# A change to a kernel

A Trainium2 kernel in raw Bass. Each change is traced through the code before it is run; then its result is given, and at the end why.

## The inputs

From the reference program:

~~~python
kernel_name = 'mk_decoder_postln_d1_seqx_r8_83a17e'
~~~

The reference program's inputs, by name, type and shape:

~~~text
x: float32 [16, 128, 128]
ctx_1024: float32 [16, 128, 128]
L0_attn_Wq: float32 [128, 128]
L0_attn_Wk: float32 [128, 128]
L0_attn_Wv: float32 [128, 128]
L0_attn_Wb: float32 [128, 4]
L0_attn_wq_conv: float32 [128, 4]
L0_attn_wk_conv: float32 [128, 4]
L0_attn_wv_conv: float32 [128, 4]
L0_attn_fir_long: float32 [4, 32, 64]
L0_attn_fir_short: float32 [4, 32, 5]
L0_attn_Wg1: float32 [144, 128]
L0_attn_bg1: float32 [128]
L0_attn_Wg2: float32 [128, 4]
L0_attn_bg2: float32 [4]
L0_attn_logit_temp: float32 [1]
L0_attn_conv_res_logit: float32 [4]
L0_attn_Wres: float32 [128, 4]
L0_attn_bres: float32 [4]
L0_attn_Wog1: float32 [136, 64]
L0_attn_bog1: float32 [64]
L0_attn_Wog2: float32 [64, 1]
L0_attn_bog2: float32 [1]
L0_attn_norm_w: float32 [32]
L0_attn_Wo: float32 [128, 128]
L0_xattn_Wq: float32 [128, 128]
L0_xattn_Wk: float32 [128, 128]
L0_xattn_Wv: float32 [128, 128]
L0_ffn_Wg: float32 [128, 8]
L0_ffn_W1: float32 [8, 128, 256]
L0_ffn_b1: float32 [8, 256]
L0_ffn_W2: float32 [8, 256, 128]
L0_ffn_b2: float32 [8, 128]
~~~

## The kernel

This version passes the check below. Parts that the changes do not touch are left out, as marked.

~~~python
from contextlib import ExitStack
import concourse.bass as bass
from concourse import mybir
F32 = mybir.dt.float32
I32 = mybir.dt.int32
ALU = mybir.AluOpType
ACT = mybir.ActivationFunctionType
AX = mybir.AxisListType
B, L, D = 16, 128, 128
H, DH = 4, 32
G = 4
NG = B // G
N = G * L
NP = B * H
GP = G * H
CH = 32
NC = L // CH
E, HID = 8, 256
NQKV = 3 * D
TAPS = 4
LONG, SHORT = 64, 5
PAD = SHORT - 1
EPS = 1e-5
FLOOR = 0.02
RSQRT_GUESS = float(0x5F3759DF)
WB = {}
# ... lines 27 to 31 left out
WB_N = _at
RB = {}
# ... lines 34 to 37 left out
RB_N = _at
CB = {}
# ... lines 40 to 43 left out
CB_N = _at
def decoder_kernel(nc, x, ctx_in, wbundle, rbundle, cbundle, ws, wog2, taps_long, w1, w2, b2, tables, decay,
                   blocks_dram, inverse_dram, out):
    stack = ExitStack()
    with stack:
        def sb(name, shape, dt=F32):
            return stack.enter_context(nc.sbuf_tensor(name, shape, dt))
        def sem(name):
            return stack.enter_context(nc.semaphore(name))
# ... lines 53 to 74 left out
        def w_of(name):
            a, b = WB[name]
            return wb[:, a:b]
        def r_of(name):
            a, b = RB[name]
            return rb[:, a:b]
        def c_of(name, i=0):
            a, _ = CB[name]
            return cb[:, a + i:a + i + 1]
# ... lines 84 to 121 left out
        def over(n, parts=128):
            for region in old:
                memory, a, size = region
                if a + n <= size:
                    region[1] += n
                    return memory[0:parts, a:a + n]
            raise AssertionError("no room")
        def over3(b, c, parts=128):
            return over(b * c, parts).rearrange("p (b c) -> p b c", b=b)
# ... lines 131 to 174 left out
        ps = [stack.enter_context(nc.psum_tensor(f"bank{i}", [128, 512], F32)) for i in range(8)]
        def bank(i, b=G):
            return ps[i][:, :].rearrange("p (b c) -> p b c", b=b)
# ... lines 178 to 204 left out
        CREDITS = {
# ... lines 206 to 213 left out
        def give_credits(eng, who):
            for n, k in CREDITS[who].items():
                eng.sem_inc(s[n], k)
        settled = {who: sem("settled_" + who) for who in ("act", "dve")}
        def settle(eng, who):
            eng.sem_inc(settled[who], 1)
        block = stack.enter_context(nc.Block())
        EARLY_LOADS, LATE_LOADS = 4, 8
        CW = 16
        CHUNKS = D // CW
# ... lines 224 to 226 left out
            def every_partition(source, a, n):
                return bass.AP(tensor=source.tensor, offset=a, ap=[[0, 128], [1, n]])
# ... lines 229 to 267 left out
            def load_xt(g):
                sp.wait_ge(s["xat_ps"], g)
                sp.dma_start(xt, x[bass.ds(g * G, G)].rearrange("b t c -> t b c")).then_inc(xt_in, 16)
            def load_x(g):
                sp.wait_ge(s["x1_ready"], g + credit["x1_ready"])
                sp.dma_start(xa, x[bass.ds(g * G, G)].rearrange("b t c -> t b c")).then_inc(xa_in, 16)
            def load_ctx(g):
                sp.wait_ge(s["ct_ps"], g)
                sp.dma_start(c_g, ctx_in[bass.ds(g * G, G)].rearrange("b t c -> t b c")).then_inc(ctx_loaded, 16)
            def store(g):
                sp.wait_ge(s["fin_ready"], g + 1 + credit["fin_ready"])
                sp.dma_start(out[bass.ds(g * G, G)].rearrange("b t c -> t b c"), fin).then_inc(stored, 16)
# ... lines 280 to 332 left out
        def _(pe):
            give_credits(pe, "pe")
            def transposes(dst, source, rows=128):
                for b in range(G):
                    last = pe.transpose(ps[dst][0:rows, b * L:(b + 1) * L], source[:, b, :], ident[:, :])
                return last
            pe.wait_ge(s["ident_ready"], 1)
            pe.wait_ge(pool_step, 13)
            def x_transposed(g):
                pe.wait_ge(x_in, 16 * (g + 1))
                pe.wait_ge(s["kb_c"], g - 1 + credit["kb_c"])
                transposes(0, x_g).then_inc(s["xt_ps"], 1)
            def project(g, b):
                pe.wait_ge(s["xc_ready"], g + 1)
                pe.wait_ge(s["proj_free"], g * G + b - 1 + credit["proj_free"])
                pr = ps[1 + b % 2]
                for k in range(TAPS):
                    first = PAD - TAPS + 1 + k
                    pe.matmul(pr[:, 0:NQKV], xc_pad[:, b, first:first + L], wtap[:, k, :],
                              start=(k == 0), stop=(k == TAPS - 1))
                pe.matmul(pr[:, NQKV:NQKV + 2 * H], xc_pad[:, b, PAD:PAD + L], w_of("gates"),
                          start=True, stop=True).then_inc(s["proj_ready"], 1)
            def q_transposed(g, x_before):
                pe.wait_ge(s["silu_ready"], (g + 1) * G)
                if x_before:
                    pe.wait_ge(s["xc_ready"], g + 2)
                transposes(0, qkv_g[:, :, 0:D]).then_inc(s["q_ps"], 1)
            def v_reversed(g):
                pe.matmul(bank(3), flip[:, :], qkv_g[:, :, 2 * D:3 * D], start=True, stop=True
                          ).then_inc(s["vrev_ps"], 1)
            def keys_transposed(g):
                pe.wait_ge(s["k_ready"], g + 1)
                pe.wait_ge(s["vrev_kept"], g + 1)
                transposes(3, kh_g).then_inc(s["kh_ps"], 1)
                pe.wait_ge(s["kb_ready"], g + 1)
                pe.wait_ge(s["q_c"], g + 1)
                transposes(0, kb_g).then_inc(s["kb_ps"], 1)
            def products(g, r):
                pe.wait_ge(s["kb_c"], g + 1 + credit["kb_c"])
                pe.wait_ge(s["kh_cready"], g + 1)
                for h in range(H):
                    pe.wait_ge(s["gram_kept"], g * 2 * H + r * H + h + 1 - H + credit["gram_kept"])
                    for b in (2 * r, 2 * r + 1):
                        last = pe.matmul(ps[4 + h][:, (b % 2) * 2 * L:(b % 2 + 1) * 2 * L], kh_c[:, h, b, :],
                                         kq_c[:, b, :, :].rearrange("p k t -> p (k t)"), start=True, stop=True)
                    last.then_inc(s["gram_ps"], 1)
            def project_step(g, more):
                project(g, 0)
                keys_transposed(g - 1)
                project(g, 1)
                project(g, 2)
                products(g - 1, 0)
                project(g, 3)
                products(g - 1, 1)
                if more:
                    x_transposed(g + 1)
                q_transposed(g, more)
                v_reversed(g)
# ... lines 391 to 442 left out
            def xat(g):
                pe.wait_ge(xt_in, 16 * (g + 1))
                pe.wait_ge(s["onc_ready"], g + credit["onc_ready"])
                transposes(0, xt).then_inc(s["xat_ps"], 1)
            def source_gate(g):
                pe.wait_ge(s["xac_ready"], g + 1)
                pe.wait_ge(s["x1_ready"], g + credit["x1_ready"])
                pe.matmul(ps[1][:, :], w_of("g1"), xa_c.rearrange("p b t -> p (b t)"), start=True, stop=False)
                pe.wait_ge(s["st_ready"], g + 1)
                transposes(0, st, 32).then_inc(s["st_ps"], 1)
                pe.wait_ge(s["stc_ready"], g + 1)
                pe.matmul(ps[1][:, :], ws_sb[:, 0:D], st_c, start=False, stop=True).then_inc(s["h1_ps"], 1)
            def source_logits(g):
                pe.wait_ge(s["h1_ready"], g + 1)
                for b in range(G):
                    last = pe.matmul(ps[0][:, b * 4:b * 4 + 4], h1[:, b * L:(b + 1) * L], w_of("g2"),
                                     start=True, stop=True)
                last.then_inc(s["logit_ps"], 1)
                pe.matmul(ps[1][0:64, :], w_of("og1"), xa_c.rearrange("p b t -> p (b t)"), start=True, stop=False)
            def output_gate(g):
                pe.wait_ge(s["ostats_ready"], g + 1 + credit["ostats_ready"])
                pe.wait_ge(s["st2v_ready"], g + 1)
                transposes(0, st2, 32).then_inc(s["st2_ps"], 1)
                pe.wait_ge(s["st2c_ready"], g + 1)
                pe.matmul(ps[1][0:64, :], ws_sb[:, D:D + 64], st2_c, start=False, stop=True).then_inc(s["h2_ps"], 1)
            def output_z(g):
                pe.wait_ge(s["h2_ready"], g + 1)
                for b in range(G):
                    last = pe.matmul(ps[0][:, b:b + 1], h2[:, b * L:(b + 1) * L], wog2_sb[:, :], start=True, stop=True)
                last.then_inc(s["z_ps"], 1)
            def ont(g):
                pe.wait_ge(s["on_ready"], g + 1)
                transposes(0, on_g).then_inc(s["ont_ps"], 1)
            def wo(g):
                pe.wait_ge(s["onc_ready"], g + 1 + credit["onc_ready"])
                for b in range(G):
                    last = pe.matmul(bank(1)[:, b, :], on_c[:, b, :], wo_n[:, :], start=True, stop=True)
                last.then_inc(s["wo_ps"], 1)
            def ct(g):
                pe.wait_ge(ctx_loaded, 16 * (g + 1))
                pe.wait_ge(s["x2_ready"], g + credit["x2_ready"])
                transposes(2, c_g).then_inc(s["ct_ps"], 1)
            def values(g):
                pe.wait_ge(s["cc_ready"], g + 1)
                for b in range(G):
                    last = pe.matmul(bank(2)[:, b, :], c_c[:, b, :], w_of("xv"), start=True, stop=True)
                last.then_inc(s["vh_ps"], 1)
            def keys(g):
                pe.wait_ge(s["vh_ready"], g + 1)
                pe.wait_ge(s["sum_started"], g + credit["sum_started"])
                pe.matmul(ps[2][:, :], w_of("xk"), c_c.rearrange("p b t -> p (b t)"), start=True, stop=True)
                pe.matmul(ps[3][:, :], w_of("xkr"), c_c.rearrange("p b t -> p (b t)"),
                          start=True, stop=True).then_inc(s["k_rot_ps"], 1)
            def x1t(g):
                pe.wait_ge(s["x1_ready"], g + 1 + credit["x1_ready"])
                pe.wait_ge(s["kr_ready"], g + 1)
                transposes(2, x1).then_inc(s["x1t_ps"], 1)
            def queries(g):
                pe.wait_ge(s["x1c_ready"], g + 1)
                pe.matmul(ps[2][:, :], w_of("xq"), x1_c.rearrange("p b t -> p (b t)"), start=True, stop=True)
                pe.matmul(ps[3][:, :], w_of("xqr"), x1_c.rearrange("p b t -> p (b t)"),
                          start=True, stop=True).then_inc(s["qx_ps"], 1)
            def scores(g):
                pe.wait_ge(s["qr_ready"], g + 1)
                for b in range(G):
                    last = pe.matmul(bank(3)[:, b, :], kr[:, b, :], qr[:, b, :], start=True, stop=True)
                last.then_inc(s["sc_ps"], 1)
            def attend(g):
                pe.wait_ge(s["sct_ready"], g + 1)
                for b in range(G):
                    last = pe.matmul(bank(2)[:, b, :], sc_t[:, b, :], vh[:, b, :], start=True, stop=True)
                last.then_inc(s["att_ps"], 1)
            def x2t(g):
                pe.wait_ge(s["x2_ready"], g + 1 + credit["x2_ready"])
                transposes(3, x2).then_inc(s["x2t_ps"], 1)
            def route(g):
                pe.wait_ge(s["x2c_ready"], g + 1)
                for b in range(G):
                    last = pe.matmul(ps[3][:, b * E:(b + 1) * E], x2_c[:, b, :], w_of("route"), start=True, stop=True)
                last.then_inc(s["route_ps"], 1)
            def second_biases(g):
                pe.wait_ge(s["score_ready"], g + 1)
                for b in range(G):
                    last = pe.transpose(ps[3][0:E, b * L:(b + 1) * L], score[:, b, :], ident[:, :])
                last.then_inc(s["scoret_ps"], 1)
                pe.wait_ge(s["scoret_ready"], g + 1)
                for b in range(G):
                    last = pe.matmul(bank(3)[:, b, :], sct[:, b * L:(b + 1) * L], b2_sb[:, :], start=True, stop=True)
                last.then_inc(s["binit_ps"], 1)
            def hidden(g, e):
                for half in range(2):
                    pe.wait_ge(s["hid_ready"], g * 2 * E + 2 * e + half - 1 + credit["hid_ready"])
                    pe.matmul(ps[4 + half][:, :], w1_sb[:, e, half * 128:half * 128 + 128],
                              x2_c.rearrange("p b t -> p (b t)"), start=True, stop=True).then_inc(s["hid_ps"], 1)
            def result(g, e):
                pe.wait_ge(s["hid_ready"], g * 2 * E + 2 * e + 2 + credit["hid_ready"])
                pe.wait_ge(s["y_added"], g * E + e - 1 + credit["y_added"])
                for b in range(G):
                    for half in range(2):
                        last = pe.matmul(bank(6 + e % 2)[:, b, :], hid[:, e % 2, half, b * L:(b + 1) * L],
                                         w2_sb[:, e, half, :], start=(half == 0), stop=(half == 1))
                last.then_inc(s["y_ps"], 1)
            pe.wait_ge(s["fir_kept"], CHUNKS)
            pe.wait_ge(w_late, 16 * LATE_LOADS)
            ct(0)
            xat(0)
            values(0)
            keys(0)
            pe.wait_ge(inverse_in, 16 * NC)
            pe.wait_ge(s["gram_kept"], 2 * H * NG + credit["gram_kept"])
            def solve_block(n, g):
                at = n * NG + g
                rows = slice(CH * n, CH * n + CH)
                if at >= 2:
                    pe.wait_ge(s["u_ready"], at - 1)
                for r in range(GP):
                    last = pe.matmul(ps[6 + at % 2][rows, r * DH:(r + 1) * DH], inv_t[rows, GP * g + r, :],
                                     vb[rows, GP * g + r, :], start=True, stop=True)
                last.then_inc(s["d_ps"], 1)
            def apply_solved(n, g):
                m = (n - 1) * NG + g
                rows = slice(CH * n, CH * n + CH)
                pe.wait_ge(s["u_ready"], m + 1)
                if m >= 2:
                    pe.wait_ge(s["r_ready"], m - 1)
                for r in range(GP):
                    last = pe.matmul(ps[4 + m % 2][rows, r * DH:(r + 1) * DH],
                                     as_t[0:CH * n, GP * g + r, 0, rows], u[0:CH * n, GP * g + r, :],
                                     start=True, stop=True)
                last.then_inc(s["a_ps"], 1)
            for g in range(NG):
                solve_block(0, g)
            for m in range((NC - 1) * NG + 1):
                if m < (NC - 1) * NG:
                    apply_solved(m // NG + 1, m % NG)
                if m:
                    pe.wait_ge(s["r_ready"], m)
                    solve_block((m - 1) // NG + 1, (m - 1) % NG)
            for g in range(NG + 1):
                if g < NG:
                    pe.wait_ge(s["u_ready"], (NC - 1) * NG + g + 1)
                    if g < 2:
                        pe.wait_ge(s["r_ready"], (NC - 1) * NG)
                    else:
                        pe.wait_ge(s["oc_ready"], g - 1)
                    for r in range(GP):
                        last = pe.matmul(ps[4 + g % 2][r % H * DH:r % H * DH + DH, r // H * L:(r // H + 1) * L],
                                         u[:, GP * g + r, :], as_t[:, GP * g + r, 1, :], start=True, stop=True)
                    last.then_inc(s["o_ps"], 1)
                if g:
                    pe.wait_ge(s["oc_ready"], g)
                    if g < 3:
                        pe.wait_ge(s["u_ready"], NC * NG)
                    else:
                        pe.wait_ge(s["delta_ready"], g - 2)
                    transposes(6 + (g - 1) % 2, o_c[:, g - 1, :, :]).then_inc(s["ot_ps"], 1)
            pe.wait_ge(s["delta_ready"], NG)
            source_gate(0)
            source_logits(0)
            output_gate(0)
            output_z(0)
            ont(0)
            wo(0)
            def step(g, experts_left):
                p, q = g - 1, g - 2
                x1t(p)
                xat(g)
                queries(p)
                source_gate(g)
                if experts_left:
                    result(q, 5)
                source_logits(g)
                if experts_left:
                    hidden(q, 7)
                scores(p)
                if experts_left:
                    result(q, 6)
                attend(p)
                if experts_left:
                    result(q, 7)
                x2t(p)
                route(p)
                hidden(p, 0)
                hidden(p, 1)
                result(p, 0)
                second_biases(p)
                ct(g)
                hidden(p, 2)
                values(g)
                result(p, 1)
                output_gate(g)
                hidden(p, 3)
                keys(g)
                output_z(g)
                result(p, 2)
                hidden(p, 4)
                result(p, 3)
                ont(g)
                hidden(p, 5)
                wo(g)
                result(p, 4)
                hidden(p, 6)
            step(1, False)
            with pe.Fori(2, NG) as g:
                step(g, True)
            p, q = NG - 1, NG - 2
            x1t(p)
            queries(p)
            result(q, 5)
            hidden(q, 7)
            scores(p)
            result(q, 6)
            attend(p)
            result(q, 7)
            x2t(p)
            route(p)
            hidden(p, 0)
            hidden(p, 1)
            result(p, 0)
            second_biases(p)
            for e in range(2, E):
                hidden(p, e)
                result(p, e - 1)
            result(p, E - 1)
        @block.scalar
        def _(act):
            give_credits(act, "act")
            def toeplitz(k):
                source = bass.AP(tensor=taps_long.tensor, offset=k * CW * (2 * L - 1),
                                 ap=[[1, 128], [2 * L - 1, CW], [1, L]])
                act.dma_start(toep[:, k % 2, :, :], source).then_inc(toep_in[k % 2], 16)
            act.wait_ge(pool_step, 13)
            def xc_columns(g):
                act.wait_ge(s["xt_ps"], g + 1)
                act.wait_ge(s["proj_ready"], G * g + credit["proj_ready"])
                act.activation(xc_pad[:, :, PAD:], bank(0), ACT.Copy).then_inc(s["xc_ready"], 1)
            def activate(g, b):
                act.wait_ge(s["vb_ready"], g + credit["vb_ready"])
                act.wait_ge(s["v_kept"], g + credit["v_kept"])
                act.wait_ge(s["q_ps"], g + credit["q_ps"])
                act.wait_ge(s["proj_ready"], g * G + b + 1 + credit["proj_ready"])
                pr = ps[1 + b % 2]
                act.activation(qkv_g[:, b, :], pr[:, 0:NQKV], ACT.Silu).then_inc(s["silu_ready"], 1)
                act.activation(graw[:, b, :], pr[:, NQKV:NQKV + 2 * H], ACT.Copy).then_inc(s["proj_free"], 1)
            def square_qk(g):
                act.wait_ge(s["silu_ready"], (g + 1) * G)
                act.wait_ge(s["k_ready"], g)
                act.activation(sq_g[:, 0:2 * G, :].rearrange("p (b k) c -> p b (k c)", b=G), qkv_g[:, :, 0:2 * D],
                               ACT.Square).then_inc(s["sq_ready"], 1)
            def gate_tanh(g):
                act.wait_ge(s["zsum_ready"], g + 1)
                act.activation(gtmp[:, :, :], graw[:, :, :], ACT.Tanh, scale=0.5).then_inc(s["tanh_ready"], 1)
            def keep_q_v(g):
                act.wait_ge(s["q_ps"], g + 1 + credit["q_ps"])
                act.wait_ge(s["gram_ps"], g * 2 * H + credit["gram_ps"])
                act.activation(kq_c[:, :, 1, :], bank(0), ACT.Copy).then_inc(s["q_c"], 1)
                act.wait_ge(s["vrev_ps"], g + 1)
                settle(act, "act")
                act.activation(src[:, bass.ds(g * G, G), 2, :], bank(3), ACT.Copy).then_inc(s["vrev_kept"], 1)
            def keep_keys(g):
                act.wait_ge(s["kh_ps"], g + 1 + credit["kh_ps"])
                for h in range(H):
                    rows = slice(DH * h, DH * h + DH)
                    last = act.activation(kh_c[rows, h, :, :], ps[3][rows, :].rearrange("p (b t) -> p b t", b=G),
                                          ACT.Copy)
                last.then_inc(s["kh_cready"], 1)
                act.wait_ge(s["kb_ps"], g + 1 + credit["kb_ps"])
                act.activation(kq_c[:, :, 0, :], bank(0), ACT.Copy).then_inc(s["kb_c"], 1)
            def project_step(g, more):
                activate(g, 0)
                keep_keys(g - 1)
                for b in range(1, G):
                    activate(g, b)
                square_qk(g)
                if more:
                    xc_columns(g + 1)
                gate_tanh(g)
                keep_q_v(g)
            xc_columns(0)
            for b in range(G):
                activate(0, b)
            toeplitz(0)
            toeplitz(1)
            act.wait_ge(s["silu_ready"], G)
            act.activation(sq_g[:, 0:2 * G, :].rearrange("p (b k) c -> p b (k c)", b=G), qkv_g[:, :, 0:2 * D],
                           ACT.Square).then_inc(s["sq_ready"], 1)
            xc_columns(1)
            gate_tanh(0)
            keep_q_v(0)
            with act.Fori(1, NG - 1) as g:
                project_step(g, True)
            project_step(NG - 1, False)
            keep_keys(NG - 1)
            def x_columns(g):
                act.wait_ge(s["xat_ps"], g + 1)
                act.wait_ge(s["z_ps"], g + credit["z_ps"])
                act.activation(xa_c, bank(0), ACT.Copy).then_inc(s["xac_ready"], 1)
            def source_gate(g):
                act.wait_ge(s["st_ps"], g + 1 + credit["st_ps"])
                act.activation(st_c, ps[0][0:32, :], ACT.Copy).then_inc(s["stc_ready"], 1)
                act.wait_ge(s["h1_ps"], g + 1)
                act.activation(h1, ps[1][:, :], ACT.Gelu, bias=c_of("bg1")).then_inc(s["h1_ready"], 1)
            def source_exp(g):
                act.wait_ge(s["lmax_ready"], g + 1)
                act.activation(pe4, lg, ACT.Exp).then_inc(s["exp_ready"], 1)
            def square_mixture(g):
                act.wait_ge(s["o_ready"], g + 1)
                act.activation(sq_g[:, 0:G, :], o_g, ACT.Square).then_inc(s["osq_ready"], 1)
            def output_gate(g):
                act.wait_ge(s["st2_ps"], g + 1 + credit["st2_ps"])
                act.activation(st2_c, ps[0][0:32, :], ACT.Copy).then_inc(s["st2c_ready"], 1)
                act.wait_ge(s["h2_ps"], g + 1)
                act.activation(h2, ps[1][0:64, :], ACT.Gelu, bias=cb[0:64, CB["bog1"][0]:CB["bog1"][1]]
                               ).then_inc(s["h2_ready"], 1)
            def output_tanh(g):
                act.wait_ge(s["z_ps"], g + 1 + credit["z_ps"])
                act.activation(og, ps[0][:, 0:G], ACT.Tanh, scale=0.5, bias=half_bog2[:, :]).then_inc(s["og_tanh"], 1)
            def on_columns(g):
                act.wait_ge(s["ont_ps"], g + 1)
                act.activation(on_c, bank(0), ACT.Copy).then_inc(s["onc_ready"], 1)
            def ctx_columns(g):
                act.wait_ge(s["ct_ps"], g + 1)
                act.activation(c_c, bank(2), ACT.Copy).then_inc(s["cc_ready"], 1)
            def keep_values(g):
                act.wait_ge(s["vh_ps"], g + 1)
                act.activation(vh, bank(2), ACT.Copy).then_inc(s["vh_ready"], 1)
            def x1_columns(g):
                act.wait_ge(s["x1t_ps"], g + 1)
                act.activation(x1_c, bank(2), ACT.Copy).then_inc(s["x1c_ready"], 1)
            def x2_columns(g):
                act.wait_ge(s["x2t_ps"], g + 1)
                act.activation(x2_c, bank(3), ACT.Copy).then_inc(s["x2c_ready"], 1)
            def route_exp(g):
                act.wait_ge(s["rmax_ready"], g + 1)
                act.activation(score, ex, ACT.Exp).then_inc(s["rexp_ready"], 1)
            def score_columns(g):
                act.wait_ge(s["scoret_ps"], g + 1)
                act.activation(sct, ps[3][0:E, :], ACT.Copy).then_inc(s["scoret_ready"], 1)
            def hidden(g, e):
                for half in range(2):
                    act.wait_ge(s["hid_ps"], g * 2 * E + 2 * e + half + 1)
                    if half == 0:
                        act.wait_ge(s["y_ps"], g * E + e - 1 + credit["y_ps"])
                    act.activation(hid[:, e % 2, half, :], ps[4 + half][:, :], ACT.Relu,
                                   bias=c_of("b1", 2 * e + half)).then_inc(s["hid_ready"], 1)
            act.wait_ge(s["v_kept"], NG + credit["v_kept"])
            act.wait_ge(s["k_ready"], NG)
            act.activation(sq_g[:, :, :], src[:, :, 3, :], ACT.Square).then_inc(s["ssq_ready"], 1)
            for g in range(NG + 1):
                if g < NG:
                    act.wait_ge(s["vt_ps"], g + 1)
                    if g >= 2:
                        act.wait_ge(s["short_ps"], g - 1)
                    act.activation(v_columns[g % 2][:, :, PAD:], bank(g % 2), ACT.Copy).then_inc(s["vc_ready"], 1)
                if g:
                    act.wait_ge(s["short_ps"], g)
                    act.activation(src[:, g * G - G:g * G, 0, :], bank(2 + (g - 1) % 2), ACT.Copy
                                   ).then_inc(s["short_ready"], 1)
            act.wait_ge(s["short_ready"], NG)
            act.wait_ge(s["sums_ready"], 1)
            act.activation(sq_g[:, :, :], src[:, :, 0, :], ACT.Square).then_inc(s["ssq_ready"], 1)
            for k in range(CHUNKS + 1):
                if k < CHUNKS:
                    act.wait_ge(s["fir_ps"], k + 1)
                    if k + 2 < CHUNKS:
                        toeplitz(k + 2)
                    if k >= 2:
                        act.wait_ge(s["firt_ps"], k - 1)
                    act.activation(fir_c[:, k % 2, :, :], bank(k % 2), ACT.Copy).then_inc(s["fir_c"], 1)
                if k:
                    act.wait_ge(s["firt_ps"], k)
                    act.activation(src[:, :, 1, (k - 1) * CW:k * CW].rearrange("p b c -> p c b"),
                                   bank(2 + (k - 1) % 2, CW)[:, :, 0:B], ACT.Copy).then_inc(s["fir_kept"], 1)
            ctx_columns(0)
            x_columns(0)
            keep_values(0)
            a0 = RB["temp"][0]
            act.activation(temp[:, 0:1], rb[:, a0:a0 + 1], ACT.Abs).then_inc(act_step, 1)
            act.wait_ge(act_step, 1)
            act.activation(temp[:, 1:2], temp[:, 0:1], ACT.Exp, scale=-1.0).then_inc(act_step, 1)
            act.wait_ge(act_step, 2)
            act.activation(temp[:, 2:3], temp[:, 1:2], ACT.Ln, bias=1.0).then_inc(act_step, 1)
            act.activation(static_g[:, :], r_of("static"), ACT.Tanh, scale=0.5).then_inc(act_step, 1)
            act.activation(half_bog2[:, :], r_of("bog2"), ACT.Copy, scale=0.5).then_inc(act_step, 1)
            act.wait_ge(act_step, 5)
            act.sem_inc(s["act_const"], 1)
            act.wait_ge(s["fir_kept"], CHUNKS)
            act.wait_ge(s["sums_ready"], 2)
            act.activation(sq_g[:, :, :], src[:, :, 1, :], ACT.Square).then_inc(s["ssq_ready"], 1)
            for n in range(NC):
                rows = slice(CH * n, CH * n + CH)
                for g in range(NG):
                    at = n * NG + g
                    act.wait_ge(s["d_ps"], at + 1)
                    act.activation(u[rows, GP * g:GP * g + GP, :],
                                   ps[6 + at % 2][rows, :].rearrange("p (r d) -> p r d", r=GP), ACT.Copy
                                   ).then_inc(s["u_ready"], 1)
            act.wait_ge(s["sums_ready"], 3)
            for g in range(NG + 1):
                if g < NG:
                    act.wait_ge(s["o_ps"], g + 1)
                    act.activation(o_c[:, g, :, :], bank(4 + g % 2), ACT.Copy).then_inc(s["oc_ready"], 1)
                if not g:
                    continue
                act.wait_ge(s["delta_ready"], g)
                rows = slice(g * G - G, g * G)
                act.activation(sq_g[:, rows, :], src[:, rows, 2, :], ACT.Square).then_inc(s["ssq_ready"], 1)
            source_gate(0)
            source_exp(0)
            square_mixture(0)
            output_gate(0)
            output_tanh(0)
            on_columns(0)
            def step(g, experts_left):
                p, q = g - 1, g - 2
                x1_columns(p)
                x_columns(g)
                source_gate(g)
                if experts_left:
                    hidden(q, 7)
                source_exp(g)
                x2_columns(p)
                route_exp(p)
                square_mixture(g)
                hidden(p, 0)
                hidden(p, 1)
                score_columns(p)
                ctx_columns(g)
                hidden(p, 2)
                keep_values(g)
                output_gate(g)
                hidden(p, 3)
                output_tanh(g)
                hidden(p, 4)
                on_columns(g)
                hidden(p, 5)
                hidden(p, 6)
            step(1, False)
            with act.Fori(2, NG) as g:
                step(g, True)
            p, q = NG - 1, NG - 2
            x1_columns(p)
            hidden(q, 7)
            x2_columns(p)
            route_exp(p)
            hidden(p, 0)
            hidden(p, 1)
            score_columns(p)
            for e in range(2, E):
                hidden(p, e)
        @block.vector
        def _(dve):
            give_credits(dve, "dve")
            base = [0, 0]
            def own(ins):
                base[1] += 1
                ins.then_inc(dve_step, 1)
                dve.wait_ge(dve_step, base[0] + base[1])
            def rsqrt(y, a, n):
                t = nt1[:, 0:n]
                own(dve.tensor_scalar(y.bitcast(I32), a.bitcast(I32), -0.5, RSQRT_GUESS, ALU.mult, ALU.add))
                for i in range(3):
                    own(dve.tensor_tensor(out=t, in0=y, in1=y, op=ALU.mult))
                    own(dve.scalar_tensor_tensor(out=t, in0=t, scalar=-0.5, in1=a, op0=ALU.mult, op1=ALU.mult))
                    own(dve.scalar_tensor_tensor(out=y, in0=t, scalar=1.5, in1=y, op0=ALU.add, op1=ALU.mult))
            def wide(a, m):
                return a.unsqueeze(len(a.shape)).broadcast_to(list(a.shape) + [m])
            def mid(a, m):
                return a.unsqueeze(1).broadcast_to([a.shape[0], m, a.shape[1]])
            dve.wait_ge(w_in, 16 * EARLY_LOADS)
            dve.wait_ge(s["ident_ready"], 1)
            dve.tensor_tensor(out=wtap[:, :, :], in0=mid(w_of("qkv"), TAPS),
                              in1=wtap[:, :, :], op=ALU.mult).then_inc(s["dve_const"], 1)
            for t in range(SHORT):
                dve.tensor_scalar(diag_short[:, t, :], ident[:, :], c_of("short", t), None, ALU.mult)
            dve.tensor_scalar(wo_n[:, :], w_of("o"), c_of("norm"), None, ALU.mult
                              ).then_inc(s["dve_const"], 1)
            dve.wait_ge(s["pool_const"], 5)
            def gate_sums(g):
                dve.wait_ge(s["proj_free"], G * (g + 1) + credit["proj_free"])
                dve.tensor_tensor(out=gtmp[:, :, :], in0=graw[:, :, :], in1=mid(r_of("gate_bias"), G),
                                  op=ALU.add).then_inc(s["zsum_ready"], 1)
            def norms(g):
                seqs = bass.ds(g * G, G)
                dve.wait_ge(s["sq_ready"], g + 1)
                own(dve.tensor_reduce(out=ss_g[:, :, :].rearrange("p b h -> p (b h)"),
                                      in_=sq_g[:, 0:2 * G, :].rearrange("p k (h d) -> p (k h) d", h=H),
                                      axis=AX.X, op=ALU.add))
                own(dve.tensor_scalar(ss_g[:, :, :], ss_g[:, :, :], 1e-6, None, ALU.add))
                rsqrt(rn_g[:, :, :].rearrange("p b h -> p (b h)"), ss_g[:, :, :].rearrange("p b h -> p (b h)"),
                      G * 2 * H)
                dve.wait_ge(s["kh_ps"], g + credit["kh_ps"])
                dve.tensor_tensor(out=kh_g[:, :, :].rearrange("p b (h d) -> p b h d", h=H),
                                  in0=qkv_g[:, :, D:2 * D].rearrange("p b (h d) -> p b h d", h=H),
                                  in1=wide(rn_g[:, :, H:2 * H], DH), op=ALU.mult).then_inc(s["k_ready"], 1)
                dve.wait_ge(s["tanh_ready"], g + 1)
                own(dve.tensor_scalar(gates[:, seqs, :], gtmp[:, :, :], 0.5, 0.5, ALU.mult, ALU.add))
                dve.wait_ge(s["k_ready"], g + 1)
                dve.wait_ge(s["kb_ps"], g + credit["kb_ps"])
                dve.tensor_tensor(out=kb_g[:, :, :].rearrange("p b (h d) -> p b h d", h=H),
                                  in0=kh_g[:, :, :].rearrange("p b (h d) -> p b h d", h=H),
                                  in1=wide(gates[:, seqs, 0:H], DH), op=ALU.mult).then_inc(s["kb_ready"], 1)
                dve.tensor_copy(rq[:, seqs, :], rn_g[:, :, 0:H])
                dve.tensor_tensor(out=vb[:, :, :].rearrange("p (b h) d -> p b h d", h=H)[:, seqs, :, :],
                                  in0=qkv_g[:, :, 2 * D:3 * D].rearrange("p b (h d) -> p b h d", h=H),
                                  in1=wide(gates[:, seqs, 0:H], DH), op=ALU.mult).then_inc(s["vb_ready"], 1)
            def mask_products(g, r):
                rows_of = as_t[:, :, :, :].rearrange("p (b h) k t -> p b h (k t)", h=H)
                for h in range(H):
                    dve.wait_ge(s["gram_ps"], g * 2 * H + r * H + h + 1 + credit["gram_ps"])
                    dve.tensor_tensor(out=rows_of[:, bass.ds(g * G + 2 * r, 2), h, :], in0=bank(4 + h, 2),
                                      in1=mid(masks[:, :, :].rearrange("p k t -> p (k t)"), 2),
                                      op=ALU.mult).then_inc(s["gram_kept"], 1)
            gate_sums(0)
            norms(0)
            PROJ_STEPS = 13
            start = base[1]
            with dve.Fori(1, NG) as g:
                base[0], base[1] = start + (g - 1) * PROJ_STEPS, 0
                mask_products(g - 1, 0)
                gate_sums(g)
                norms(g)
                mask_products(g - 1, 1)
            assert base[1] == PROJ_STEPS, base[1]
            base[0], base[1] = 0, start + (NG - 1) * PROJ_STEPS
            for r in range(2):
# ... lines 969 to 1004 left out
            def by_head(a):
                return a.rearrange("p b (h d) -> p b h d", h=H)
# ... lines 1007 to 1019 left out
            def source_moments(k):
                head_moments(lambda i: st_all[:, :, 4 * k + i], B)
                own(dve.tensor_tensor(out=st_all[:, :, 4 * k:4 * k + 4], in0=st_all[:, :, 4 * k:4 * k + 4],
                                      in1=mid(stat_scale[:, 0:4], B), op=ALU.mult))
                dve.sem_inc(s["stats_ready"], 1)
            def source_logits(g):
                dve.wait_ge(s["logit_ps"], g + 1)
                own(dve.scalar_tensor_tensor(out=lg, in0=ps[0][:, 0:16].rearrange("p (b k) -> p b k", b=G),
                                             scalar=temp[:, 4:5], in1=bg2_t[:, :, :], op0=ALU.mult, op1=ALU.add))
                own(dve.tensor_reduce(out=red, in_=lg, axis=AX.X, op=ALU.max))
                dve.tensor_tensor(out=lg, in0=lg, in1=wide(red, 4), op=ALU.subtract).then_inc(s["lmax_ready"], 1)
            def source_weights(g):
                seqs = bass.ds(g * G, G)
                dve.wait_ge(s["exp_ready"], g + 1)
                own(dve.tensor_reduce(out=red, in_=pe4, axis=AX.X, op=ALU.add))
                own(dve.reciprocal(red, red))
                own(dve.tensor_tensor(out=pw, in0=pe4, in1=wide(red, 4), op=ALU.mult))
                own(dve.tensor_scalar(pw, pw, FLOOR, None, ALU.max))
                own(dve.tensor_reduce(out=red, in_=pw, axis=AX.X, op=ALU.add))
                own(dve.reciprocal(red, red))
                own(dve.tensor_tensor(out=pw, in0=pw, in1=wide(red, 4), op=ALU.mult))
                own(dve.tensor_tensor(out=w0, in0=gates[:, seqs, H:2 * H], in1=mid(static_g[:, :], G), op=ALU.mult))
                own(dve.tensor_tensor(out=w0, in0=w0, in1=wide(pw[:, :, 0], H), op=ALU.add))
# ... lines 1043 to 1055 left out
            def mixture_stats(g):
                dve.wait_ge(s["osq_ready"], g + 1)
                dve.wait_ge(s["o_ready"], g + 1)
                dve.wait_ge(s["st2_ps"], g + credit["st2_ps"])
                head_sums(o_g, sq_g[:, 0:G, :], lambda k: st2[:, :, k], G)
                head_moments(lambda k: st2[:, :, k], G)
                dve.tensor_tensor(out=st2[:, :, 0:4], in0=st2[:, :, 0:4], in1=mid(stat_scale[:, 0:4], G),
                                  op=ALU.mult).then_inc(s["ostats_ready"], 1)
            def gated(g):
                dve.wait_ge(s["og_tanh"], g + 1)
                own(dve.tensor_scalar(og, og, 0.5, 0.5, ALU.mult, ALU.add))
                own(dve.tensor_tensor(out=sm1[:, 0:G], in0=og, in1=og, op=ALU.mult))
                own(dve.tensor_tensor(out=ogr, in0=sumq[:, 0:G * H].rearrange("p (b h) -> p b h", b=G),
                                      in1=wide(sm1[:, 0:G], H), op=ALU.mult))
                own(dve.tensor_scalar(ogr, ogr, 1.0 / DH, EPS, ALU.mult, ALU.add))
                rsqrt(sm2[:, 0:G * H], ogr.rearrange("p b h -> p (b h)"), G * H)
                own(dve.tensor_tensor(out=ogr, in0=sm2[:, 0:G * H].rearrange("p (b h) -> p b h", b=G),
                                      in1=wide(og, H), op=ALU.mult))
                dve.tensor_tensor(out=by_head(on_g), in0=by_head(o_g), in1=wide(ogr, DH), op=ALU.mult
                                  ).then_inc(s["on_ready"], 1)
            def x1_norm(g):
                dve.wait_ge(s["wo_ps"], g + 1)
                dve.wait_ge(xa_in, 16 * (g + 1))
                own(dve.tensor_tensor(out=y_g, in0=bank(1), in1=xa, op=ALU.add))
                layernorm(y_g, x1, "x1_ready")
            def rotate_keys(g):
                dve.wait_ge(s["k_rot_ps"], g + 1)
                own(dve.tensor_tensor(out=kt, in0=bank(3), in1=mid(tab[:, 3, :], G), op=ALU.mult))
                own(dve.tensor_tensor(out=kr, in0=bank(2), in1=mid(tab[:, 2, :], G), op=ALU.mult))
                dve.tensor_tensor(out=kr, in0=kr, in1=kt, op=ALU.add).then_inc(s["kr_ready"], 1)
            def rotate_queries(g):
                dve.wait_ge(s["qx_ps"], g + 1)
                own(dve.tensor_tensor(out=qt, in0=bank(3), in1=mid(tab[:, 1, :], G), op=ALU.mult))
                own(dve.tensor_tensor(out=qr, in0=bank(2), in1=mid(tab[:, 0, :], G), op=ALU.mult))
                dve.tensor_tensor(out=qr, in0=qr, in1=qt, op=ALU.add).then_inc(s["qr_ready"], 1)
            def decay_scores(g):
                dve.wait_ge(s["sc_ps"], g + 1)
                dve.tensor_tensor(out=sc_t, in0=bank(3), in1=mid(decay_sb[:, :], G), op=ALU.mult
                                  ).then_inc(s["sct_ready"], 1)
            def x2_norm(g):
                dve.wait_ge(s["att_ps"], g + 1)
                dve.wait_ge(s["x1_ready"], g + 1 + credit["x1_ready"])
                own(dve.tensor_tensor(out=y_g, in0=bank(2), in1=x1, op=ALU.add))
                layernorm(y_g, x2, "x2_ready")
            def route_max(g):
                dve.wait_ge(s["route_ps"], g + 1)
                logits = ps[3][:, 0:G * E].rearrange("p (b e) -> p b e", b=G)
                own(dve.tensor_reduce(out=red, in_=logits, axis=AX.X, op=ALU.max))
                dve.tensor_tensor(out=ex, in0=logits, in1=wide(red, E), op=ALU.subtract
                                  ).then_inc(s["rmax_ready"], 1)
            def choose(g):
                dve.wait_ge(s["rexp_ready"], g + 1)
                for k, op in enumerate((ALU.is_ge, ALU.is_gt)):
                    own(dve.tensor_tensor(out=cmp_[:, :, :, k, :], in0=score.unsqueeze(2).broadcast_to([128, G, E, E]),
                                          in1=wide(score, E), op=op))
                for k in range(2):
                    own(dve.tensor_tensor(out=cmp_[:, :, :, k, :], in0=cmp_[:, :, :, k, :],
                                          in1=tie[:, k, :, :].unsqueeze(1).broadcast_to([128, G, E, E]), op=ALU.mult))
                own(dve.tensor_reduce(out=rank, in_=cmp_.rearrange("p b i k j -> p (b i) (k j)"), axis=AX.X,
                                      op=ALU.add))
                own(dve.scalar_tensor_tensor(out=ex, in0=rank, scalar=2.0, in1=score, op0=ALU.is_lt, op1=ALU.mult))
                own(dve.tensor_reduce(out=red, in_=ex, axis=AX.X, op=ALU.add))
                own(dve.reciprocal(red, red))
                dve.tensor_tensor(out=score, in0=ex, in1=wide(red, E), op=ALU.mult).then_inc(s["score_ready"], 1)
            def start_sum(g):
                dve.wait_ge(s["x2_ready"], g + 1 + credit["x2_ready"])
                dve.wait_ge(s["binit_ps"], g + 1)
                dve.wait_ge(s["fin_ready"], g + credit["fin_ready"])
                own(dve.tensor_tensor(out=acc, in0=bank(3), in1=x2, op=ALU.add))
                dve.sem_inc(s["sum_started"], 1)
                dve.wait_ge(s["score_ready"], g + 1)
            def add(g, e):
                dve.wait_ge(s["y_ps"], g * E + e + 1 + credit["y_ps"])
                for b in range(G):
                    last = dve.scalar_tensor_tensor(out=acc[:, b, :], in0=bank(6 + e % 2)[:, b, :],
                                                    scalar=score[:, b, e:e + 1], in1=acc[:, b, :],
                                                    op0=ALU.mult, op1=ALU.add)
                last.then_inc(s["y_added"], 1)
                dve.wait_ge(s["y_added"], g * E + e + 1 + credit["y_added"])
            def finish(g):
                dve.wait_ge(stored, 16 * (g + 1))
                layernorm(acc, fin, "fin_ready")
            source_sums(3, 0, B, 1)
            dve.sem_inc(s["sums_ready"], 1)
            source_moments(3)
            dve.wait_ge(blocks_in, 16)
            for j in range(CH - 1):
                n = CH - 1 - j
                p = prod[:, 0:2 * (j + 1) * n].rearrange("p (a c i) -> p a c i", a=2, c=j + 1)
                own(dve.tensor_tensor(out=p, in0=blk[:, :, j, j + 1:].unsqueeze(2).broadcast_to([128, 2, j + 1, n]),
                                      in1=wide(inv[:, :, 0:j + 1, j], n), op=ALU.mult))
                own(dve.tensor_tensor(out=inv[:, :, 0:j + 1, j + 1:], in0=inv[:, :, 0:j + 1, j + 1:], in1=p,
                                      op=ALU.subtract))
            dve.sem_inc(s["solved"], 1)
            source_sums(0, 0, B, 2)
            dve.sem_inc(s["sums_ready"], 1)
            source_moments(0)
            source_sums(1, 0, B, 3)
            dve.sem_inc(s["sums_ready"], 1)
            rotate_keys(0)
            for n in range(1, NC):
                rows = slice(CH * n, CH * n + CH)
                for g in range(NG):
                    dve.wait_ge(s["a_ps"], (n - 1) * NG + g + 1)
                    pairs = vb[rows, GP * g:GP * g + GP, :]
                    dve.tensor_tensor(out=pairs, in0=pairs,
                                      in1=ps[4 + ((n - 1) * NG + g) % 2][rows, :].rearrange("p (r d) -> p r d", r=GP),
                                      op=ALU.subtract).then_inc(s["r_ready"], 1)
            source_moments(1)
            dve.wait_ge(s["act_const"], 1)
            own(dve.tensor_scalar(static_g[:, :], static_g[:, :], 0.5, 0.5, ALU.mult, ALU.add))
            a0 = RB["temp"][0]
            own(dve.scalar_tensor_tensor(out=temp[:, 3:4], in0=rb[:, a0:a0 + 1], scalar=0.0, in1=temp[:, 2:3],
                                         op0=ALU.max, op1=ALU.add))
            own(dve.reciprocal(temp[:, 4:5], temp[:, 3:4]))
            own(dve.tensor_scalar(bg2_t[:, :, :], mid(r_of("bg2"), G), temp[:, 4:5], None, ALU.mult))
            dve.wait_ge(s["fir_ps"], CHUNKS)
            for g in range(NG):
                dve.wait_ge(s["ot_ps"], g + 1)
                dve.tensor_tensor(out=src[:, g * G:g * G + G, 2, :].rearrange("p b (h d) -> p b h d", h=H),
                                  in0=ps[6 + g % 2][:, :].rearrange("p (b h d) -> p b h d", b=G, h=H),
                                  in1=wide(rq[:, g * G:g * G + G, :], DH), op=ALU.mult
                                  ).then_inc(s["delta_ready"], 1)
                if g:
                    source_sums(2, g * G - G, g * G, 3 + g)
            source_sums(2, B - G, B, 3 + NG)
            source_moments(2)
            dve.wait_ge(pool_step, 15)
            dve.wait_ge(w_late, 16 * LATE_LOADS)
            source_logits(0)
            source_weights(0)
            mixture(0)
            mixture_stats(0)
            gated(0)
            x1_norm(0)
            def step(g, experts_left):
                p, q = g - 1, g - 2
                if experts_left:
                    add(q, 4)
                rotate_queries(p)
                if experts_left:
                    add(q, 5)
                source_logits(g)
                decay_scores(p)
                source_weights(g)
                if experts_left:
                    add(q, 6)
                x2_norm(p)
                if experts_left:
                    add(q, 7)
                mixture(g)
                route_max(p)
                choose(p)
                mixture_stats(g)
                if experts_left:
                    finish(q)
                start_sum(p)
                add(p, 0)
                add(p, 1)
                rotate_keys(g)
                gated(g)
                add(p, 2)
                add(p, 3)
                x1_norm(g)
            step(1, False)
            MIX_STEPS = 101
            start = base[1]
            with dve.Fori(2, NG) as g:
                base[0], base[1] = start + (g - 2) * MIX_STEPS, 0
                step(g, True)
            assert base[1] == MIX_STEPS, base[1]
            base[0], base[1] = 0, start + (NG - 2) * MIX_STEPS
            p, q = NG - 1, NG - 2
            add(q, 4)
            rotate_queries(p)
            add(q, 5)
            decay_scores(p)
            add(q, 6)
            x2_norm(p)
            add(q, 7)
            finish(q)
            route_max(p)
            choose(p)
            start_sum(p)
            for e in range(E):
                add(p, e)
            finish(p)
def xpos_tables():
    import numpy as np
    half = D // 2
    scale_vec = (np.arange(0, D, 2, dtype=np.float32) + np.float32(0.4 * D)) / np.float32(1.4 * D)
    pos = np.arange(L, dtype=np.float32)
    scale = scale_vec[None, :] ** (pos / np.float32(512.0))[:, None]
    freqs = np.float32(1.0) / np.float32(10000.0) ** (np.arange(half, dtype=np.float32) / np.float32(half))
    angle = (pos[:, None] * freqs[None, :]).astype(np.float64)
    sign = np.tile(np.array([-1.0, 1.0]), half)
    out = []
    for sc in (scale.astype(np.float64), 1.0 / scale.astype(np.float64)):
        out += [np.repeat(np.cos(angle) * sc, 2, axis=1), np.repeat(np.sin(angle) * sc, 2, axis=1) * sign]
    return np.ascontiguousarray(np.stack(out).transpose(2, 0, 1).astype(np.float32))
def decay_table():
    import numpy as np
    diff = np.arange(L)[None, :] - np.arange(L)[:, None]
    return np.where(diff >= 0, 0.96875 ** np.maximum(diff, 0), 0.0).astype(np.float32)
def kernel(**inputs):
    import numpy as np
    import concourse.bacc as bacc
    from concourse.bass_utils import run_bass_kernel_spmd
    a = {k: np.asarray(v) for k, v in inputs.items()}
    w = {k[8:]: v for k, v in a.items() if k.startswith("L0_attn_")}
    swap = np.arange(D) ^ 1
    wbundle = np.concatenate(
        [w["Wq"], w["Wk"], w["Wv"], w["Wb"], w["Wres"], w["Wg1"][:D], w["Wog1"][:D], w["Wg2"], w["Wo"],
         a["L0_xattn_Wq"], a["L0_xattn_Wq"][:, swap], a["L0_xattn_Wk"], a["L0_xattn_Wk"][:, swap],
         a["L0_xattn_Wv"], a["L0_ffn_Wg"]], axis=1)
    taps = np.concatenate([w["wq_conv"], w["wk_conv"], w["wv_conv"]], axis=0).T
    rbundle = np.concatenate([np.zeros(H, np.float32), w["bres"], w["bg2"], w["logit_temp"],
                              w["conv_res_logit"], w["bog2"], taps.reshape(-1)])
    col = [w["bg1"][:, None], np.concatenate([w["bog1"], np.zeros(D - D // 2, np.float32)])[:, None],
           np.tile(w["norm_w"], H)[:, None], w["fir_short"].reshape(D, SHORT),
           a["L0_ffn_b1"].reshape(2 * E, 128).T]
    cbundle = np.concatenate(col, axis=1)
    ws = np.zeros((32, D + D // 2), np.float32)
    ws[:16, :D] = w["Wg1"][D:]
    ws[:8, D:] = w["Wog1"][D:]
    taps_long = np.zeros((D, 2 * L - 1), np.float32)
    taps_long[:, L - 1:L - 1 + LONG] = w["fir_long"].reshape(D, LONG)[:, ::-1]
    arrays = {
        "x": a["x"], "ctx_in": a["ctx_1024"], "wbundle": wbundle, "rbundle": rbundle, "cbundle": cbundle, "ws": ws,
        "wog2": w["Wog2"], "taps_long": taps_long, "w1": a["L0_ffn_W1"], "w2": a["L0_ffn_W2"], "b2": a["L0_ffn_b2"],
        "tables": xpos_tables(), "decay": decay_table(),
    }
    arrays = {k: np.ascontiguousarray(v) for k, v in arrays.items()}
    nc = bacc.Bacc("TRN2", target_bir_lowering=False, num_devices=1)
    args = [nc.dram_tensor(k, v.shape, mybir.dt.from_np(v.dtype), kind="ExternalInput").ap()
            for k, v in arrays.items()]
    args += [nc.dram_tensor(k, (NP, NC, CH, CH), F32, kind="Internal").ap() for k in ("blocks", "inverses")]
    out = nc.dram_tensor("result", (B, L, D), F32, kind="ExternalOutput").ap()
    decoder_kernel(nc, *args, out)
    r = run_bass_kernel_spmd(nc, [arrays], core_ids=[0])
    return r.results[0]["result"]
~~~

## The check

Each version is built for the chip and then run in the instruction-level simulator with its race detector on. The run must end, and the outputs must be finite and agree with the reference within bounds. A version can fail by a data race, a semaphore race, a deadlock, NaN or inf, wrong values, a read of memory that it has not written, or a refusal by the build. The simulator fills memory that was never written with NaN and refuses most reads of bytes that still belong to an earlier tile.

## Change 1, to the kernel above

~~~diff
--- before.py
+++ after.py
@@ -608,13 +608,12 @@
                 x1t(p)
                 xat(g)
                 queries(p)
-                source_gate(g)
                 if experts_left:
                     result(q, 5)
+                    hidden(q, 7)
+                source_gate(g)
+                scores(p)
                 source_logits(g)
-                if experts_left:
-                    hidden(q, 7)
-                scores(p)
                 if experts_left:
                     result(q, 6)
                 attend(p)
@@ -636,8 +635,8 @@
                 output_z(g)
                 result(p, 2)
                 hidden(p, 4)
+                ont(g)
                 result(p, 3)
-                ont(g)
                 hidden(p, 5)
                 wo(g)
                 result(p, 4)
@@ -857,9 +856,9 @@
                 p, q = g - 1, g - 2
                 x1_columns(p)
                 x_columns(g)
-                source_gate(g)
                 if experts_left:
                     hidden(q, 7)
+                source_gate(g)
                 source_exp(g)
                 x2_columns(p)
                 route_exp(p)
@@ -1191,15 +1190,16 @@
             def step(g, experts_left):
                 p, q = g - 1, g - 2
                 if experts_left:
+                    add(q, 3)
                     add(q, 4)
                 rotate_queries(p)
                 if experts_left:
                     add(q, 5)
+                decay_scores(p)
                 source_logits(g)
-                decay_scores(p)
-                source_weights(g)
                 if experts_left:
                     add(q, 6)
+                source_weights(g)
                 x2_norm(p)
                 if experts_left:
                     add(q, 7)
@@ -1215,7 +1215,6 @@
                 rotate_keys(g)
                 gated(g)
                 add(p, 2)
-                add(p, 3)
                 x1_norm(g)
             step(1, False)
             MIX_STEPS = 101
@@ -1226,6 +1225,7 @@
             assert base[1] == MIX_STEPS, base[1]
             base[0], base[1] = 0, start + (NG - 2) * MIX_STEPS
             p, q = NG - 1, NG - 2
+            add(q, 3)
             add(q, 4)
             rotate_queries(p)
             add(q, 5)
~~~

### Trace

1. Hunks in order.
 - PE `step`: `hidden(q,7)` (banks 4, 5) moves right behind `result(q,5)`. Both now precede `source_gate(g)` (banks 1, 0), and `scores(p)` (bank 3) precedes `source_logits(g)` (banks 0, 1).
 - PE: `ont(g)` (bank 0, `ont_ps`) precedes `result(p,3)` (bank 7, `y_ps`).
 - ACT: `hidden(q,7)` precedes `source_gate(g)`.
 - DVE: `add(q,3)` opens the step; `decay_scores` precedes `source_logits`; `add(q,6)` precedes `source_weights`.
 - DVE: `add(p,3)` leaves the step end, and the epilogue gains `add(q,3)`.

2. Are all adds kept, once each and in order? Trip g=1 adds (0,0..2). Trip 2 adds (0,3..7), then (1,0..2). Trip 3 adds (1,3..7), then (2,0..2). The epilogue adds (2,3..7) and (3,0..7). So `y_added`, waited as `g * E + e + 1`, counts as before. `add` contains no `own`, so `MIX_STEPS = 101` still holds.

3. Does `result` starve at the step end? `result(p,4)` waits for `y_added` at 8p+3, which means adds 0 to 2. `add(p,2)` stands before `x1_norm(g)`, so it does not depend on the `wo` wait there. The next step's `result(q,5)` needs 8q+4, supplied by `add(q,3)`. That add needs `y_ps` 8q+4, from `result(q,3)` in the previous step. For g=2, q=0, the values are 4 and 4. The pair is satisfiable.

4. Opening of the middle trip g=2, p=1, q=0. PE `queries(1)` needs `x1c_ready` 2, from ACT's first item. DVE does add(0,3), add(0,4), then `rotate_queries(1)` on `qx_ps`. PE `result(0,5)` needs `hid_ready` 12, already made by ACT's earlier hidden calls. PE `hidden(0,7)` waits for 14 and 15; 14 comes from `hidden(0,6)`, 15 from ACT's first half of hidden(0,7). That ACT call waits for `y_ps` 6, and `result(0,5)` precedes it on PE. There is no cycle.

5. `source_gate(2)`: PE transposes `st`, then waits for `stc_ready`. ACT reaches that after `hidden(0,7)`, whose two matmuls PE has already issued. The swaps on the two engines match. The producer of `st_ready` is left out, but the diff changes none of its printed operands or waits.

6. Does DVE wait for scores too early? `decay_scores(1)` waits for `sc_ps`. PE `scores(1)` needs `qr_ready`, raised before `add(0,5)`, and its predecessor `source_gate` needs nothing later from DVE on the printed lines. Next, `source_logits(2)` on PE needs `h1_ready`, and DVE then reads bank 0. ACT's `source_exp` follows `lmax_ready`. `add(0,6)` needs `result(0,6)`, which waits for `y_added` 5 (`add(0,4)`) and `hid_ready` 14. `source_weights` gets `exp_ready`, so the chain ends.

7. Bank 3: `scores` overwrites the rotated query product only after `qr_ready`. Bank 2: `attend` waits for `sct_ready`, after both rotary reads. Bank 0: `source_logits` follows `h1_ready`, hence the `st_c` copy. Bank 1: `h1_ready` also follows the Gelu read before `og1` starts there. Each read is closed by a semaphore carried by an engine instruction, matching the Trainium skill's PSUM rule to guard by bank.

8. Could moved experts read the next group's data? ACT writes `x2_c` for p only after `x2t_ps`; PE `hidden(q,7)` precedes that transpose and ACT waited for its `hid_ps`. `score` is rewritten by `route_exp(p)` after `rmax_ready`, and `route_max(p)` follows `add(q,7)`. `hid` slot 1 is rewritten for e=7 only after `y_ps` covers result 5. `acc` is finished after all eight adds.

9. `ont(g)` before `result(p,3)`: `on_ready` comes from `gated(g)`, which needs `og_tanh`, from `output_z` earlier on PE. DVE before `gated` needs `result(p,1)` and `keys(g)`, both earlier on PE. ACT `hidden(p,4)` needs `y_ps` 8p+3, from `result(p,2)`. `hidden(p,5)` needs `result(p,3)`, whose own wait is `add(p,1)`. Bank 0's last read, the tanh, is ordered by `og_tanh`. The order works.

10. New DVE neighbours: `lg` is written without `own`, but `source_weights` waits for `exp_ready`, which follows `lmax_ready`, so reuse of `red` is ordered. `source_weights` now meets `x2_norm` directly. `decay_scores` writes `sc_t`, whose previous reader finished before `att_ps`. The adds still end with their `y_added` wait.

11. Trips 1 and 3 and the epilogue follow the same counts; in trip 1 the expert calls are absent on all three engines. The riskiest new access is `result(q,5)` into bank 7 with `add(q,3)` deferred; `pe.wait_ge(s["y_added"], g * E + e - 1 + credit["y_added"])` closes it. No fault is found, and a pass is expected.

Verdict before the run: it passes the check (chance of passing: 92 in 100).

### Result

The version passed the check.

## Why change 1 passed

A near version deadlocked:

~~~text
DeadlockException: Deadlock detected!
simulate(): machine quiescent with 10 timeline(s) still parked — deadlock:
  Core 0: PE waits for ACT, ACT waits for PE.
  The program has branches, so an instruction said to be still to come may never run.
  Core 0: PE is stuck at I-1736 (Matmult, kernel.py:454): stc_ready (Sem167) is 2 and must be >= 3. ACT I-2592 (Activation, kernel.py:742) would add 1, but comes 5 instructions after I-4735, where ACT is stuck.
[cut]
~~~

From that version to this one:

~~~diff
--- before.py
+++ after.py
@@ -611,7 +611,6 @@
                 if experts_left:
                     result(q, 5)
+                    hidden(q, 7)
                 source_gate(g)
-                if experts_left:
-                    hidden(q, 7)
                 scores(p)
                 source_logits(g)
~~~

The easiest place to break was the order of expert 7's hidden matmuls against the source gate, because PE and ACT each wait for the other in both.

ACT now runs `hidden(q, 7)` before `source_gate(g)`. Its half 0 waits for `g * 2 * E + 2 * e + half + 1`, which is `hid_ps` 15 for group 0. PE's calls through `hidden(0, 6)` supply 14. In the passing version, PE issues `hidden(q, 7)` right after `result(q, 5)`, before its own `source_gate(g)`, so 15 and 16 arrive.

The near version kept PE's `source_gate(g)` first. There PE reached `pe.wait_ge(s["stc_ready"], g + 1)`; the message shows 2 where 3 is needed, so g = 2. The `st_c` copy that would add 1 lies behind ACT's stuck instruction I-4735, which is likely the half-0 `hid_ps` wait. The message states the cycle: PE waits for ACT, ACT waits for PE.

ACT's other wait, `y_ps` for `hidden(0, 7)`, is met by `result(0, 5)`, which precedes it on PE. The deciding rule comes from the code's waits: each engine works through its stream in order, so the two calls must stand in compatible order on PE and ACT. The chip was not run.

The trace in hindsight. Step 5 decided it: "The swaps on the two engines match", with step 4 for the `y_ps` side.

Step 4 is false in "15 from ACT's first half of hidden(0,7)". Net of credit, PE's halves wait for `hid_ready` 13 and 14; 14 is the second half of `hidden(0, 6)`, so neither waits for ACT's expert 7.

Step 11 is false in "in trip 1 the expert calls are absent": only the q calls are; `hidden(p, 0)` to `hidden(p, 6)` and `result(p, 0)` to `result(p, 4)` still run there.

The rest of the recounts hold. Step 5 leans on the left-out producer of `st_ready`; the pass settles it for the simulator.

To carry over. When a call is moved past another on one engine and both handshake with a second engine, compare the order of the two calls on both engines, and count what each wait has received when its engine reaches it.
